# A change to a kernel

A Trainium2 kernel in raw Bass. Each change is traced through the code before it is run; then its result is given, and at the end why.

## The inputs

From the reference program:

~~~python
kernel_name = 'mk_adj_resnorm_d1_adj_r2_ba96ea'
_drawn_inputs = setup_inputs
def setup_inputs(seed: int=0):
    np.random.seed(seed)
    _w = jnp.asarray
    def _rec_inputs():
        import jax
        import jax.numpy as jnp
        _gk = jax.random.key(seed)
        x = 7.22e-05 + 1 * jax.random.normal(jax.random.fold_in(_gk, 1), (128, 64, 512), jnp.float32)
        _a = jax.random.bernoulli(jax.random.fold_in(_gk, 2), 0.0625, (64, 64))
        _a = jnp.logical_or(_a, jnp.eye(64, dtype=bool))
        _af = _a.astype(jnp.float32)
        adj = _af
        return (x, adj)
    x, adj = _rec_inputs()
    def _L0_gnn_setup():
        import jax, jax.numpy as jnp
        import numpy as np
        EPS = 1e-08
        def _row_stochastic_causal(A, causal_mask):
            A = A * causal_mask
            deg = jnp.maximum(A.sum(axis=-1, keepdims=True), EPS)
            return A / deg
        key = jax.random.key(seed)
        k = jax.random.split(key, 5)
        B, N, D = (4, 1024, 512)
        s = 1.0 / np.sqrt(D)
        h = jax.random.normal(k[0], (B, N, D), dtype=jnp.float32)
        W_lang = jax.random.normal(k[1], (D, D), dtype=jnp.float32) * s
        W_grav = jax.random.normal(k[2], (D, D), dtype=jnp.float32) * s
        W_V = jax.random.normal(k[3], (D, D), dtype=jnp.float32) * s
        W_O = jax.random.normal(k[4], (D, D), dtype=jnp.float32) * s
        causal_mask = jnp.tril(jnp.ones((N, N), dtype=jnp.float32))
        gate_logit = jnp.zeros((), jnp.float32)
        log_sigma = jnp.zeros((), jnp.float32)
        return {'h': h, 'causal_mask': causal_mask, 'W_lang': W_lang, 'W_grav': W_grav, 'W_V': W_V, 'W_O': W_O, 'gate_logit': gate_logit, 'log_sigma': log_sigma}
    _L0_gnn_all = _L0_gnn_setup()
    _L0_gnn_in = {k: v for k, v in _L0_gnn_all.items() if k in ('W_lang', 'W_grav', 'W_V', 'W_O', 'gate_logit', 'log_sigma')}
    del _L0_gnn_all
    return {'x': x, 'adj': adj, 'L0_gnn_W_lang': _L0_gnn_in['W_lang'], 'L0_gnn_W_grav': _L0_gnn_in['W_grav'], 'L0_gnn_W_V': _L0_gnn_in['W_V'], 'L0_gnn_W_O': _L0_gnn_in['W_O'], 'L0_gnn_gate_logit': _L0_gnn_in['gate_logit'], 'L0_gnn_log_sigma': _L0_gnn_in['log_sigma']}
def setup_inputs(seed=0):
    import zlib
    import numpy as np
    out = dict(_drawn_inputs(seed))
    spreads = {}
    factors = {}
    for name, (base, spread) in spreads.items():
        noise = np.random.default_rng([zlib.crc32(name.encode()), seed]).standard_normal(out[name].shape)
        drawn = base * np.exp(spread * noise) if base else spread * noise
        out[name] = jnp.asarray(drawn.astype(out[name].dtype))
    for name, factor in factors.items():
        out[name] = (out[name] * factor).astype(out[name].dtype)
    return out
~~~

## The kernel

This version passes the check below. Parts that the changes do not touch are left out, as marked.

~~~python
from contextlib import ExitStack
import concourse.bass as bass
from concourse import mybir
from concourse.alu_op_type import AluOpType as ALU
ACT = mybir.ActivationFunctionType
F32 = mybir.dt.float32
F32R = mybir.dt.float32r
AX_X = mybir.AxisListType.X
P = 128
EPS_DEG = 1e-8
EPS_LN = 1e-5
LANG, GRAV = 0, 1
def adj_resnorm(nc, x, adj, w_lang, w_grav, w_v, w_o, gate_logit, log_sigma, out):
    NGRAPH, N, D = x.shape
    DC = D // P
    TILES = 4
    ROWS = TILES * P
    GROUPS = NGRAPH * N // ROWS
    RING = 4
# ... lines 20 to 26 stand in the diff
    x_rows = x.rearrange("(g t a) n d -> g t (a n) d", t=TILES, a=2)
    out_rows = out.rearrange("(g t a) n d -> g t (a n) d", t=TILES, a=2)
    AHEAD = SETUP_JOBS
    def first_job(g):
        return AHEAD + OJOBS if isinstance(g, int) and g == 0 else g * JOBS + AHEAD
    def first_hi(g):
        return g * HI_JOBS + (SETUP_JOBS + TJOBS)
    with ExitStack() as ctx:
        def sb(name, shape, dt=F32):
            return ctx.enter_context(nc.sbuf_tensor(name, shape, dt))
        def sem(name):
            return ctx.enter_context(nc.semaphore(name))
        ring = [ctx.enter_context(nc.psum_tensor(f"ring{i}", [P, 512], F32)) for i in range(RING)]
        gram = ctx.enter_context(nc.psum_tensor("gram", [P, TILES, 2, P], F32))
        trans = ctx.enter_context(nc.psum_tensor("trans", [P, TILES, P], F32))
        spread_ps = ctx.enter_context(nc.psum_tensor("spread_ps", [P, TILES, 2, N], F32))
# ... lines 43 to 55 left out
        minus_half = sb("minus_half", [P, TILES])
        plus_half = sb("plus_half", [P, TILES])
        ln_eps = sb("ln_eps", [P, TILES])
        w_rows = [sb(f"w_rows{i}", [P, DC, D]) for i in range(4)]
        u_hi = sb("u_hi", [P, 2, DC, D], F32R)
        u_lo = sb("u_lo", [P, 2, DC, D], F32R)
        c_hi = sb("c_hi", [P, DC, D], F32R)
        c_lo = sb("c_lo", [P, DC, D], F32R)
        xs = [sb(f"x{i}", [P, TILES, D]) for i in range(2)]
        hT_hi = [sb(f"hT_hi{i}", [P, DC, ROWS], F32R) for i in range(2)]
        hT_lo = [sb(f"hT_lo{i}", [P, DC, ROWS], F32R) for i in range(2)]
        yT_hi = sb("yT_hi", [P, DC, 2, ROWS], F32R)
        yT_lo = sb("yT_lo", [P, DC, 2, ROWS], F32R)
        v_hi = sb("v_hi", [P, TILES, D], F32R)
        v_lo = sb("v_lo", [P, TILES, D], F32R)
        w_hi = [yT_hi[:, :, i, :] for i in range(2)] + [v_hi[:, :, :]]
        w_lo = [yT_lo[:, :, i, :] for i in range(2)] + [v_lo[:, :, :]]
        woT_hi, woT_lo = hT_hi[1], hT_lo[1]
        raw, sym, att, att_s = (w_rows[0][:, i, :].rearrange("p (t w m) -> p t w m", w=2, m=N) for i in range(DC))
        diag = w_rows[1][:, 0, :].rearrange("p (t w m) -> p t w m", w=2, m=N)
        lang0, dist, expd = (w_rows[1][:, 1, i * TILES * N:(i + 1) * TILES * N].rearrange("p (t m) -> p t m", m=N)
                             if i < 2 else
                             w_rows[1][:, 2, 0:TILES * N].rearrange("p (t m) -> p t m", m=N) for i in range(3))
# ... lines 79 to 87 left out
        deg = sb("deg", [P, TILES, 2])
        deg_r = sb("deg_r", [P, TILES, 2])
        factor = sb("factor", [P, TILES, 2])
# ... lines 91 to 101 stand in the diff
        w_hi_ready = sem("w_hi_ready")
        w_lo_ready = sem("w_lo_ready")
# ... lines 104 to 109 stand in the diff
        sigma_exp = sem("sigma_exp")
        ring_filled = sem("ring_filled")
        hi_written = sem("hi_written")
        ring_drained = sem("ring_drained")
        gram_filled = sem("gram_filled")
# ... lines 115 to 134 left out
        kT_hi_ready = sem("kT_hi_ready")
        kT_lo_ready = sem("kT_lo_ready")
        stats_ready = sem("stats_ready")
# ... lines 138 to 143 stand in the diff
        def own(a, graph, *index):
            return a[(slice(graph * N, (graph + 1) * N), *index, slice(graph * N, (graph + 1) * N))]
        def groups(eng, first, middle, last):
            first(0, 0)
            with eng.Fori(0, GROUPS // 2 - 1) as pair:
                middle(pair * 2 + 1, 1)
                middle(pair * 2 + 2, 0)
            last(GROUPS - 1, 1)
        block = ctx.enter_context(nc.Block())
        @block.sync
        def _(sp):
            for which, w in enumerate((w_lang, w_grav)):
                for e in range(DC):
                    sp.dma_start(w_rows[which][:, e, :], w[e * P:(e + 1) * P, :]).then_inc(w_loaded[which][e], 16)
            for t in range(TILES):
                sp.dma_start(xs[0][:, t, :], x_rows[0, t]).then_inc(x_loaded[0], 16)
            sp.dma_start(w_rows[3][:, :, :], w_o.rearrange("(c p) d -> p c d", p=P)).then_inc(wo_loaded, 16)
            sp.dma_start(w_rows[2][:, :, :], w_v.rearrange("(c p) d -> p c d", p=P)).then_inc(wv_loaded, 16)
            for t in range(TILES):
                sp.dma_start(xs[1][:, t, :], x_rows[1, t]).then_inc(x_loaded[1], 16)
            def load(g, par):
                for t in range(TILES):
# ... lines 166 to 181 stand in the diff
            pool.memset(ident[:, :], 0.0).then_inc(consts, 1)
            pool.memset(same_graph[:, :].bitcast(F32), 0.0).then_inc(consts, 1)
            pool.memset(kmat[:, :, :], 0.0).then_inc(consts, 1)
            pool.memset(minus_half[:, :], -0.5).then_inc(consts, 1)
            pool.memset(plus_half[:, :], 0.5).then_inc(consts, 1)
            pool.memset(ln_eps[:, :], EPS_LN).then_inc(consts, 1)
            pool.memset(least_sum[:, :, :], EPS_DEG).then_inc(consts, 1)
            pool.wait_ge(consts, 7)
            pool.affine_select(out=ident[:, :], in_=ident[:, :], compare_op=ALU.not_equal, fill=1.0,
                               base=0, pattern=[[-1, P]], channel_multiplier=1).then_inc(consts, 1)
# ... lines 192 to 199 left out
            pool.tensor_tensor(mask[:, :], adj_own[:, :], not_eye[:, :], ALU.mult).then_inc(consts, 1)
            pool.wait_ge(scalars, 8)
            def norms(g):
                pool.wait_ge(diag_ready, g * 2 + 2)
                pool.tensor_tensor(exp_bias[:, :], norm2[:, :, GRAV], exponent_scale[:, :],
                                   ALU.mult).then_inc(cols_ready, 1)
                pool.tensor_scalar(clamped[:, :], norm2[:, :, LANG], EPS_DEG * EPS_DEG, None,
                                   ALU.max).then_inc(clamp_ready, 1)
                pool.tensor_copy(cols[:, :, GRAV], norm2[:, :, GRAV]).then_inc(cols_ready, 1)
                pool.wait_ge(clamp_ready, g + 1)
                pool.tensor_tensor(cols[:, :, LANG], clamped[:, :], minus_half[:, :],
                                   ALU.pow).then_inc(cols_ready, 1)
                pool.tensor_tensor(norm[:, :], clamped[:, :], plus_half[:, :], ALU.pow).then_inc(norm_ready, 1)
# ... lines 213 to 249 stand in the diff
                            last = pe.matmul(u_banks[which][i][:, i * P:], w[a][:, e, i * P:(i + 1) * P], w[b][:, e, i * P:],
                                             start=(e == 0 and n == 0), stop=(e == DC - 1 and n == 2))
                        if e == DC - 1:
# ... lines 253 to 260 stand in the diff
                    last.then_inc(ring_filled, 1)
# ... lines 262 to 274 stand in the diff
                                            xs[par][:, t, c * P:(c + 1) * P], ident[:, :])
                    last.then_inc(ring_filled, 1)
            def z_job(job, k, par):
                which, j = divmod(k, DC)
                take(job + k)
                pairs = []
                for i in range(j + 1):
# ... lines 282 to 306 stand in the diff
                    last = pe.transpose(trans[:, t, :], raw[:, t, :, :].rearrange("p w m -> p (w m)"), ident[:, :])
                last.then_inc(rawT_filled, 1)
            def spread(g):
                pe.wait_ge(cols_d_ready, g * 2 + 2)
                for part in range(2):
                    last = pe.matmul(spread_ps[:, :, :, :].rearrange("p t w m -> p (t w m)"), same_graph[:, :],
                                     cols_d[:, part].rearrange("p t w m -> p (t w m)"),
                                     start=(part == 0), stop=(part == 1))
                last.then_inc(spread_filled, 1)
            def k_transposes(g):
                pe.wait_ge(k_ready, g * 2 + 2)
                for t in range(TILES):
                    last = pe.transpose(trans[:, t, :], kmat[:, t, :], ident[:, :])
                last.then_inc(kT_filled, 1)
            def out_jobs(job, off, g):
                pe.wait_ge(kT_lo_ready, g + 1)
                for t in range(TILES):
                    take(job + (off + t))
                    split3(ring[(off + t) % RING][:, :],
                           [(kT_hi[:, t, :], kT_lo[:, t, :], v_hi[:, t, :], v_lo[:, t, :])]).then_inc(ring_filled, 1)
            def turn(g, par, post=True, ahead=True):
                job = first_job(g)
                for k in range(ZJOBS):
                    z_job(job, k, par)
                grams(job, g, par, post)
                off = ZJOBS
# ... lines 333 to 357 stand in the diff
            def hi(job, dst, src, scale=1.0):
                act.wait_ge(ring_filled, job + 1)
                act.activation(dst, src, ACT.Copy, scale=scale).then_inc(hi_written, 1)
            def z_hi(job, k):
                which, j = divmod(k, DC)
                hi(job + k, yT_hi[:, j, which, :], ring[k % RING][:, :])
            def exps(g):
                act.wait_ge(dist_ready, g + 1)
                for t in range(TILES):
                    act.activation(expd[:, t, :], dist[:, t, :], ACT.Exp, bias=exp_bias[:, t:t + 1],
                                   scale=scal[:, 7:8]).then_inc(exp_ready, 1)
# ... lines 369 to 374 stand in the diff
            def turn(g, par, post=True, ahead=True):
                job = first_job(g)
                z_hi(job, 0)
# ... lines 378 to 386 stand in the diff
                for b in range(2):
                    act.wait_ge(gram_filled, g * 2 + (b + 1))
                    tiles = slice(2 * b, 2 * b + 2)
                    for a in range(2):
                        act.activation(raw[a * N:(a + 1) * N, tiles, :, :], own(gram, a, tiles, slice(0, 2)),
# ... lines 392 to 404 stand in the diff
                    act.activation(w_hi[which][:, e, :], w_rows[which][:, e, :], ACT.Copy).then_inc(w_hi_ready, 1)
# ... lines 406 to 432 stand in the diff
                dve.wait_ge(hi_written, count)
                dve.tensor_tensor(dst, src, hi_part.bitcast(F32), ALU.subtract).then_inc(ring_drained, 1)
            def z_lo(base, k):
                which, j = divmod(k, DC)
                lo(base + (k + 1), yT_lo[:, j, which, :], ring[k % RING][:, :], yT_hi[:, j, which, :])
            def symmetric(g):
                dve.wait_ge(diag_ready, g * 2 + 2)
                dve.wait_ge(rawT_filled, g + 1)
                for a in range(2):
                    rows = slice(a * N, (a + 1) * N)
                    for w in range(2):
                        dve.tensor_tensor(sym[rows, :, w, :], trans[w * N:(w + 1) * N, :, rows],
                                          raw[rows, :, w, :], ALU.add).then_inc(sym_ready, 1)
                dve.wait_ge(sym_ready, g * 4 + 4)
                dve.scalar_tensor_tensor(out=lang0[:, :, :], in0=sym[:, :, LANG, :], scalar=0.0,
                                         in1=over_tiles(mask), op0=ALU.max, op1=ALU.mult).then_inc(lang0_ready, 1)
            def diagonals(g):
                dve.wait_ge(raw_copied, g * 4 + 4)
                dve.scalar_tensor_tensor(out=diag[:, :, :, :].rearrange("p t w m -> p (t w) m"),
                                         in0=raw[:, :, :, :].rearrange("p t w m -> p (t w) m"), scalar=2.0,
# ... lines 453 to 458 stand in the diff
                dve.wait_ge(cols_ready, g * 3 + 3)
                dve.tensor_copy(cols_r[:, 0], cols[:, :, :]).then_inc(cols_r_ready, 1)
                dve.wait_ge(cols_r_ready, g * 2 + 1)
                dve.tensor_tensor(cols_r[:, 1], cols[:, :, :], cols_r[:, 0].bitcast(F32),
                                  ALU.subtract).then_inc(cols_r_ready, 1)
                dve.wait_ge(cols_r_ready, g * 2 + 2)
                for part in range(2):
                    dve.tensor_tensor(cols_d[:, part].rearrange("p t w m -> p (t w) m"),
                                      ident_own[:, :].rearrange("p (t m) -> p t m", t=1)
                                      .to_broadcast([P, 2 * TILES, N]),
                                      cols_r[:, part].bitcast(F32).rearrange("p t (w m) -> p (t w) m", m=1)
                                      .to_broadcast([P, 2 * TILES, N]), ALU.mult).then_inc(cols_d_ready, 1)
            def distances(g):
                dve.wait_ge(spread_filled, g + 1)
                dve.scalar_tensor_tensor(out=dist[:, :, :], in0=sym[:, :, GRAV, :], scalar=-2.0,
                                         in1=spread_ps[:, :, GRAV, :], op0=ALU.mult,
                                         op1=ALU.add).then_inc(dist_ready, 1)
                dve.wait_ge(lang0_ready, g + 1)
                dve.tensor_tensor(att[:, :, LANG, :], lang0[:, :, :], spread_ps[:, :, LANG, :],
                                  ALU.mult).then_inc(lang_ready, 1)
            def gravity(g):
                dve.wait_ge(exp_ready, g * TILES + TILES)
                dve.scalar_tensor_tensor(out=att[:, :, GRAV, :], in0=expd[:, :, :], scalar=1.0,
                                         in1=over_tiles(mask), op0=ALU.min, op1=ALU.mult).then_inc(grav_ready, 1)
                dve.wait_ge(grav_ready, g + 1)
                dve.wait_ge(lang_ready, g + 1)
                dve.tensor_reduce(rowsum[:, :, :], att[:, :, :, :], AX_X, ALU.add).then_inc(sums_ready, 1)
                dve.wait_ge(norm_ready, g * 2 + 2)
                dve.wait_ge(sums_ready, g * 2 + 1)
                dve.tensor_tensor(deg[:, :, :], rowsum[:, :, :], least_sum[:, :, :], ALU.max).then_inc(sums_ready, 1)
                dve.wait_ge(sums_ready, g * 2 + 2)
                dve.reciprocal(deg_r[:, :, :], deg[:, :, :]).then_inc(factor_ready, 1)
                dve.wait_ge(factor_ready, g * 2 + 1)
                dve.tensor_tensor(factor[:, :, :], deg_r[:, :, :], w_pair[:, :, :],
                                  ALU.mult).then_inc(factor_ready, 1)
            def combine(g):
                dve.wait_ge(factor_ready, g * 2 + 2)
                dve.tensor_tensor(att_s[:, :, :, :].rearrange("p t w m -> p (t w) m"),
                                  att[:, :, :, :].rearrange("p t w m -> p (t w) m"),
                                  factor[:, :, :].rearrange("p t (w m) -> p (t w) m", m=1)
                                  .to_broadcast([P, 2 * TILES, N]), ALU.mult).then_inc(scaled_ready, 1)
                dve.wait_ge(scaled_ready, g + 1)
                for a in range(2):
                    rows = slice(a * N, (a + 1) * N)
                    dve.tensor_tensor(own(kmat, a, slice(0, TILES)), att_s[rows, :, LANG, :],
                                      att_s[rows, :, GRAV, :], ALU.add).then_inc(k_ready, 1)
            def kT_lo_part(g):
                dve.wait_ge(kT_hi_ready, g + 1)
                dve.tensor_tensor(kT_lo[:, :, :], trans[:, :, :], kT_hi[:, :, :].bitcast(F32),
# ... lines 508 to 527 stand in the diff
            def turn(g, par, post=True, ahead=True):
                job = first_job(g)
                base = first_hi(g)
                z_lo(base, 0)
                if post:
                    distances(g - 1)
                z_lo(base, 1)
                z_lo(base, 2)
                if post:
                    gravity(g - 1)
                z_lo(base, 3)
                if post:
                    combine(g - 1)
                for k in range(DC, ZJOBS):
                    z_lo(base, k)
# ... lines 543 to 584 stand in the diff
                    dve.tensor_tensor(w_lo[which][:, e, :], w_rows[which][:, e, :],
                                      w_hi[which][:, e, :].bitcast(F32), ALU.subtract).then_inc(w_lo_ready, 1)
            dve.wait_ge(consts, 8)
# ... lines 588 to 591 left out
            dve.tensor_scalar(scal[:, 4:5], scal[:, 2:3], 1.0, None, ALU.add).then_inc(scalars, 1)
            dve.tensor_tensor(scal[:, 6:7], scal[:, 3:4], scal[:, 3:4], ALU.mult).then_inc(scalars, 1)
# ... lines 594 to 597 left out
            dve.tensor_scalar(scal[:, 7:8], scal[:, 8:9], -0.5, None, ALU.mult).then_inc(scalars, 1)
            dve.tensor_copy(w_pair[:, :, 0], scal[:, 5:6].to_broadcast([P, TILES])).then_inc(scalars, 1)
            dve.wait_ge(scalars, 6)
            dve.tensor_scalar(w_pair[:, :, 1], w_pair[:, :, 0], -1.0, 1.0, ALU.mult, ALU.add).then_inc(scalars, 1)
# ... lines 602 to 611 stand in the diff
                    if i < DC - 1:
# ... lines 613 to 642 stand in the diff
    import numpy as _np
    import concourse.bacc as _bacc
# ... lines 645 to 659 left out
~~~

## The check

Each version is built for the chip and then run in the instruction-level simulator with its race detector on. The run must end, and the outputs must be finite and agree with the reference within bounds. A version can fail by a data race, a semaphore race, a deadlock, NaN or inf, wrong values, a read of memory that it has not written, or a refusal by the build. The simulator fills memory that was never written with NaN and refuses most reads of bytes that still belong to an earlier tile.

## Change 1, to the kernel above

~~~diff
--- before.py
+++ after.py
@@ -20,7 +20,7 @@
     ZJOBS, VJOBS, TJOBS, OJOBS = 2 * DC, TILES, DC, TILES
     JOBS = ZJOBS + VJOBS + TJOBS + OJOBS
     HI_JOBS = ZJOBS + VJOBS + TJOBS
-    U_JOB, WOT_JOB, XT0_JOB, C_JOB = 0, 2 * DC, 3 * DC, 3 * DC + TJOBS
+    U_JOB, WOT_JOB, XT0_JOB, C_JOB = (0, 2 * DC + TJOBS), DC, 2 * DC, 3 * DC + TJOBS
     SETUP_JOBS = 2 * DC + DC + DC
     assert ROWS == 512 and P == 2 * N and D == 512 and JOBS % RING == 0 and SETUP_JOBS % RING == 0
     assert GROUPS % 2 == 0 and GROUPS >= 4
@@ -91,11 +91,13 @@
         kmat = sb("kmat", [P, TILES, P])
         kT_hi = sb("kT_hi", [P, TILES, P], F32R)
         kT_lo = sb("kT_lo", [P, TILES, P], F32R)
-        res = sb("res", [P, TILES, D])
+        res = w_rows[2:4]
         stats = sb("stats", [P, TILES, 6])
         moments = sb("moments", [P, TILES, 2])
         var_eps = sb("var_eps", [P, TILES])
+        minus_mean = sb("minus_mean", [P, TILES])
         rstd = sb("rstd", [P, TILES])
+        shift = sb("shift", [P, TILES])
         w_loaded = [[sem(f"w_loaded{i}_{e}") for e in range(DC)] for i in range(2)]
         wv_loaded = sem("wv_loaded")
         wo_loaded = sem("wo_loaded")
@@ -104,6 +106,7 @@
         small_loaded = sem("small_loaded")
         x_loaded = [sem(f"x_loaded{i}") for i in range(2)]
         out_stored = sem("out_stored")
+        warm_up_ready = sem("warm_up_ready")
         consts = sem("consts")
         own_ready = sem("own_ready")
         scalars = sem("scalars")
@@ -138,6 +141,7 @@
         moments_ready = sem("moments_ready")
         var_ready = sem("var_ready")
         rstd_ready = sem("rstd_ready")
+        shift_ready = sem("shift_ready")
         out_ready = sem("out_ready")
         def over_tiles(a):
             return a[:, :].rearrange("p (t m) -> p t m", t=1).to_broadcast([P, TILES, N])
@@ -166,16 +170,16 @@
                     sp.wait_ge(ring_drained, first_job(g) + (ZJOBS + t + 1))
                     src = x_rows[bass.ds(g + 1, 1), t].rearrange("g p d -> (g p) d")
                     sp.dma_start(xs[1 - par][:, t, :], src).then_inc(x_loaded[1 - par], 16)
-            def store(g):
+            def store(g, par):
                 for t in range(TILES):
                     sp.wait_ge(out_ready, g * TILES + (t + 1))
                     dst = out_rows[bass.ds(g, 1), t].rearrange("g p d -> (g p) d")
-                    sp.dma_start(dst, res[:, t, :]).then_inc(out_stored, 16)
+                    sp.dma_start(dst, res[par][:, t, :]).then_inc(out_stored, 16)
             def turn(g, par):
                 load(g, par)
-                store(g - 1)
-            groups(sp, lambda g, par: None, turn, lambda g, par: store(g - 1))
-            store(GROUPS - 1)
+                store(g - 1, 1 - par)
+            groups(sp, lambda g, par: None, turn, lambda g, par: store(g - 1, 1 - par))
+            store(GROUPS - 1, 1)
             sp.wait_ge(out_stored, 16 * TILES * GROUPS)
         @block.gpsimd
         def _(pool):
@@ -213,37 +217,47 @@
                 pool.wait_ge(norm_ready, g * 2 + 1)
                 pool.tensor_tensor(least_sum[:, :, LANG], norm[:, :], least_sum[:, :, GRAV],
                                    ALU.mult).then_inc(norm_ready, 1)
-            def deviations(g):
-                pool.wait_ge(moments_ready, g * TILES + TILES)
-                pool.tensor_tensor(var_eps[:, :], moments[:, :, 1], ln_eps[:, :], ALU.add).then_inc(var_ready, 1)
-                pool.wait_ge(var_ready, g + 1)
-                pool.tensor_tensor(rstd[:, :], var_eps[:, :], minus_half[:, :], ALU.pow).then_inc(rstd_ready, 1)
+            def deviations(count, n, tiles):
+                pool.wait_ge(moments_ready, count)
+                pool.tensor_tensor(var_eps[:, tiles], moments[:, tiles, 1], ln_eps[:, tiles],
+                                   ALU.add).then_inc(var_ready, 1)
+                pool.tensor_scalar(minus_mean[:, tiles], moments[:, tiles, 0], -1.0, None,
+                                   ALU.mult).then_inc(var_ready, 1)
+                pool.wait_ge(var_ready, n * 2 + 2)
+                pool.tensor_tensor(rstd[:, tiles], var_eps[:, tiles], minus_half[:, tiles],
+                                   ALU.pow).then_inc(rstd_ready, 1)
+                pool.wait_ge(rstd_ready, n + 1)
+                pool.tensor_tensor(shift[:, tiles], minus_mean[:, tiles], rstd[:, tiles],
+                                   ALU.mult).then_inc(shift_ready, 1)
             def turn(g, par):
+                deviations(g * TILES, g - 1, slice(0, TILES))
                 norms(g)
-                deviations(g - 1)
-            groups(pool, lambda g, par: norms(g), turn, turn)
+            def last_turn(g, par):
+                norms(g)
+                deviations(g * TILES, g - 1, slice(0, TILES))
+            groups(pool, lambda g, par: norms(g), turn, last_turn)
+            pool.wait_ge(out_ready, (GROUPS - 1) * TILES)
             for t in range(TILES):
-                pool.wait_ge(moments_ready, (GROUPS - 1) * TILES + t + 1)
-                pool.tensor_tensor(var_eps[:, t:t + 1], moments[:, t, 1:2], ln_eps[:, t:t + 1],
-                                   ALU.add).then_inc(var_ready, 1)
-                pool.wait_ge(var_ready, GROUPS + t)
-                pool.tensor_tensor(rstd[:, t:t + 1], var_eps[:, t:t + 1], minus_half[:, t:t + 1],
-                                   ALU.pow).then_inc(rstd_ready, 1)
+                deviations((GROUPS - 1) * TILES + t + 1, GROUPS - 1 + t, slice(t, t + 1))
         @block.tensor
         def _(pe):
             def take(job):
                 if not (isinstance(job, int) and job < RING):
                     pe.wait_ge(ring_drained, job - (RING - 1))
-            def split3(psum, pairs):
+            def split3(psum, pairs, first=True, final=True):
                 n = 0
                 for a_hi, a_lo, b_hi, b_lo in pairs:
                     for a, b in ((a_hi, b_hi), (a_hi, b_lo), (a_lo, b_hi)):
                         n += 1
-                        last = pe.matmul(psum, a, b, start=(n == 1), stop=(n == 3 * len(pairs)))
+                        last = pe.matmul(psum, a, b, start=(first and n == 1), stop=(final and n == 3 * len(pairs)))
                 return last
-            def set_up_u(which):
+            def warm_up(n):
+                pe.wait_ge(warm_up_ready, 1)
+                for _ in range(n):
+                    pe.matmul(gram[:, 0, :, :], hT_hi[1][:, 0, 0:P], hT_hi[1][:, 0, 0:2 * P], start=True, stop=True)
+            def set_up_u(which, chunks):
                 w = (w_hi[which], w_lo[which])
-                for e in range(DC):
+                for e in chunks:
                     pe.wait_ge(w_lo_ready, which * DC + e + 1)
                     for i in range(DC):
                         for n, (a, b) in enumerate(((0, 0), (0, 1), (1, 0))):
@@ -253,8 +267,8 @@
                             last.then_inc(ring_filled, 1)
             def set_up_woT():
                 pe.wait_ge(wo_loaded, 16)
-                pe.wait_ge(ring_drained, DC)
                 for f in range(DC):
+                    take(WOT_JOB + f)
                     for e in range(DC):
                         last = pe.transpose(ring[f][:, e * P:(e + 1) * P],
                                             w_rows[3][:, e, f * P:(f + 1) * P], ident[:, :])
@@ -262,13 +276,13 @@
             def set_up_c():
                 pe.wait_ge(w_lo_ready, 3 * DC)
                 for i in range(DC):
-                    take(C_JOB + i)
+                    pe.wait_ge(ring_drained, XT0_JOB + i + 1)
                     rows = slice(i * P, (i + 1) * P)
                     split3(ring[i][:, :], [(w_hi[2][:, f, rows], w_lo[2][:, f, rows], woT_hi[:, f, :], woT_lo[:, f, :])
                                            for f in range(DC)]).then_inc(ring_filled, 1)
-            def x_transposes(job, off, g, par):
+            def x_transposes(job, off, g, par, chunks):
                 pe.wait_ge(x_loaded[par], g * (8 * TILES) + 8 * TILES * (2 - par))
-                for c in range(DC):
+                for c in chunks:
                     take(job + (off + c))
                     for t in range(TILES):
                         last = pe.transpose(ring[(off + c) % RING][:, t * P:(t + 1) * P],
@@ -282,25 +296,34 @@
                     pairs.append((u_hi[:, which, i, j * P:(j + 1) * P], u_lo[:, which, i, j * P:(j + 1) * P],
                                   hT_hi[par][:, i, :], hT_lo[par][:, i, :]))
                 split3(ring[k % RING][:, :], pairs).then_inc(ring_filled, 1)
+            def v_part(off, t, par, chunks):
+                tile = slice(t * P, (t + 1) * P)
+                return split3(ring[off % RING][:, :],
+                              [(hT_hi[par][:, c, tile], hT_lo[par][:, c, tile], c_hi[:, c, :], c_lo[:, c, :])
+                               for c in chunks], first=(chunks[0] == 0), final=(chunks[-1] == DC - 1))
             def v_job(job, off, t, par):
                 take(job + off)
+                v_part(off, t, par, range(DC)).then_inc(ring_filled, 1)
+            def gram_part(t, par, chunks):
                 tile = slice(t * P, (t + 1) * P)
-                split3(ring[off % RING][:, :],
-                       [(hT_hi[par][:, c, tile], hT_lo[par][:, c, tile], c_hi[:, c, :], c_lo[:, c, :])
-                        for c in range(DC)]).then_inc(ring_filled, 1)
+                for c in chunks:
+                    for n, (a, b) in enumerate(((hT_hi, yT_hi), (hT_hi, yT_lo), (hT_lo, yT_hi))):
+                        last = pe.matmul(gram[:, t, :, :], a[par][:, c, tile], b[:, c, :, tile],
+                                         start=(c == 0 and n == 0), stop=(c == DC - 1 and n == 2))
+                return last
             def grams(job, g, par, post):
-                for t in range(TILES):
-                    tile = slice(t * P, (t + 1) * P)
-                    for c in range(DC):
-                        if t == 0 and c == DC - 1 and post:
-                            k_transposes(g - 1)
-                        if t == 0:
-                            pe.wait_ge(ring_drained, job + (DC + 1 + c))
-                        for n, (a, b) in enumerate(((hT_hi, yT_hi), (hT_hi, yT_lo), (hT_lo, yT_hi))):
-                            last = pe.matmul(gram[:, t, :, :], a[par][:, c, tile], b[:, c, :, tile],
-                                             start=(c == 0 and n == 0), stop=(c == DC - 1 and n == 2))
-                    if t % 2:
-                        last.then_inc(gram_filled, 1)
+                early = range(DC - 1)
+                for c in early:
+                    pe.wait_ge(ring_drained, job + (DC + 1 + c))
+                    gram_part(0, par, (c,))
+                gram_part(2, par, early)
+                if post:
+                    k_transposes(g - 1)
+                pe.wait_ge(ring_drained, job + ZJOBS)
+                gram_part(0, par, (DC - 1,))
+                gram_part(1, par, range(DC)).then_inc(gram_filled, 1)
+                gram_part(2, par, (DC - 1,))
+                gram_part(3, par, range(DC)).then_inc(gram_filled, 1)
             def raw_transposes(g):
                 pe.wait_ge(raw_copied, g * 4 + 4)
                 for t in range(TILES):
@@ -333,25 +356,35 @@
                 if post:
                     out_jobs(job, off, g - 1)
                     off += OJOBS
-                v_job(job, off, 0, par)
-                raw_transposes(g)
-                v_job(job, off + 1, 1, par)
-                if not ahead:
+                if ahead:
+                    v_job(job, off, 0, par)
+                    raw_transposes(g)
+                    for t in range(1, TILES):
+                        v_job(job, off + t, t, par)
+                    x_transposes(job, off + VJOBS, g + 1, 1 - par, range(DC - 1))
                     spread(g)
-                v_job(job, off + 2, 2, par)
-                v_job(job, off + 3, 3, par)
-                if ahead:
-                    x_transposes(job, off + VJOBS, g + 1, 1 - par)
+                    x_transposes(job, off + VJOBS, g + 1, 1 - par, (DC - 1,))
+                else:
+                    raw_transposes(g)
+                    v_job(job, off, 0, par)
+                    v_job(job, off + 1, 1, par)
                     spread(g)
+                    v_job(job, off + 2, 2, par)
+                    take(job + (off + 3))
+                    v_part(off + 3, 3, par, range(DC // 2))
+                    k_transposes(g)
+                    v_part(off + 3, 3, par, range(DC // 2, DC)).then_inc(ring_filled, 1)
+            warm_up(16)
+            set_up_u(LANG, range(DC))
+            set_up_u(GRAV, range(DC // 2))
             pe.wait_ge(consts, 8)
-            set_up_u(LANG)
-            set_up_u(GRAV)
             set_up_woT()
-            x_transposes(XT0_JOB, 0, 0, 0)
+            set_up_u(GRAV, range(DC // 2, DC - 1))
+            x_transposes(XT0_JOB, 0, 0, 0, range(DC))
+            set_up_u(GRAV, (DC - 1,))
             set_up_c()
             pe.wait_ge(own_ready, 4)
             groups(pe, lambda g, par: turn(g, par, post=False), turn, lambda g, par: turn(g, par, ahead=False))
-            k_transposes(GROUPS - 1)
             out_jobs(GROUPS * JOBS + (AHEAD - TJOBS), 0, GROUPS - 1)
         @block.scalar
         def _(act):
@@ -369,6 +402,10 @@
             def kT_hi_part(g):
                 act.wait_ge(kT_filled, g + 1)
                 act.activation(kT_hi[:, :, :], trans[:, :, :], ACT.Copy).then_inc(kT_hi_ready, 1)
+            def normalise_tile(count, t, par):
+                act.wait_ge(shift_ready, count)
+                act.activation(res[par][:, t, :], res[par][:, t, :], ACT.Identity, bias=shift[:, t:t + 1],
+                               scale=rstd[:, t:t + 1]).then_inc(out_ready, 1)
             def v_his(job, off, tiles):
                 for t in tiles:
                     hi(job + (off + t), v_hi[:, t, :], ring[(off + t) % RING][:, :])
@@ -378,9 +415,7 @@
                 z_hi(job, 1)
                 if post:
                     exps(g - 1)
-                z_hi(job, 2)
-                z_hi(job, 3)
-                for k in range(DC, ZJOBS):
+                for k in range(2, ZJOBS):
                     z_hi(job, k)
                 if post:
                     kT_hi_part(g - 1)
@@ -392,13 +427,26 @@
                                        ACT.Copy).then_inc(raw_copied, 1)
                 off = ZJOBS + (OJOBS if post else 0)
                 if ahead:
-                    v_his(job, off, range(TILES))
+                    if post:
+                        v_his(job, off, (0, 1))
+                        for t in (0, 1):
+                            normalise_tile(g, t, 1 - par)
+                        v_his(job, off, (2,))
+                        for t in (2, 3):
+                            normalise_tile(g, t, 1 - par)
+                        v_his(job, off, (3,))
+                    else:
+                        v_his(job, off, range(TILES))
                     for c in range(DC):
                         hi(job + (off + VJOBS + c), hT_hi[1 - par][:, c, :], ring[(off + c) % RING][:, :])
                 else:
                     v_his(job, off, (0, 1))
                     exps(g)
-                    v_his(job, off, (2, 3))
+                    v_his(job, off, (2,))
+                    kT_hi_part(g)
+                    v_his(job, off, (3,))
+                    for t in range(TILES):
+                        normalise_tile(g, t, 1 - par)
             for which in range(2):
                 for e in range(DC):
                     act.wait_ge(w_loaded[which][e], 16)
@@ -406,27 +454,29 @@
             act.wait_ge(small_loaded, 64)
             act.activation(scal[:, 2:3], scal[:, 0:1], ACT.Exp, scale=-1.0).then_inc(sigma_exp, 1)
             act.activation(scal[:, 3:4], scal[:, 1:2], ACT.Exp).then_inc(sigma_exp, 1)
-            for which in range(2):
+            def u_his(which):
                 for i in range(DC):
                     bank = u_banks[which][i]
-                    act.wait_ge(ring_filled, U_JOB + which * DC + i + 1)
+                    act.wait_ge(ring_filled, U_JOB[which] + i + 1)
                     a = act.activation(u_hi[:, which, i, i * P:(i + 1) * P], bank[:, i * P:(i + 1) * P],
                                        ACT.Copy, scale=0.5)
                     if i < DC - 1:
                         a = act.activation(u_hi[:, which, i, (i + 1) * P:], bank[:, (i + 1) * P:], ACT.Copy)
                     a.then_inc(hi_written, 1)
-                if which == LANG:
-                    act.wait_ge(wv_loaded, 16)
-                    for e in range(DC):
-                        act.activation(w_hi[2][:, e, :], w_rows[2][:, e, :], ACT.Copy).then_inc(w_hi_ready, 1)
+            u_his(LANG)
             for f in range(DC):
                 hi(WOT_JOB + f, woT_hi[:, f, :], ring[f][:, :])
+            act.wait_ge(wv_loaded, 16)
+            for e in range(DC):
+                act.activation(w_hi[2][:, e, :], w_rows[2][:, e, :], ACT.Copy).then_inc(w_hi_ready, 1)
             for c in range(DC):
                 hi(XT0_JOB + c, hT_hi[0][:, c, :], ring[c][:, :])
+            u_his(GRAV)
             for i in range(DC):
                 hi(C_JOB + i, c_hi[:, i, :], ring[i][:, :])
             groups(act, lambda g, par: turn(g, par, post=False), turn, lambda g, par: turn(g, par, ahead=False))
-            kT_hi_part(GROUPS - 1)
+            for t in range(TILES):
+                normalise_tile(GROUPS + t, t, 1)
         @block.vector
         def _(dve):
             def lo(count, dst, src, hi_part):
@@ -453,6 +503,7 @@
                                          in1=ident_own[:, :].rearrange("p (t m) -> p t m", t=1)
                                          .to_broadcast([P, 2 * TILES, N]),
                                          op0=ALU.mult, op1=ALU.mult).then_inc(diag_ready, 1)
+            def squared_norms(g):
                 dve.wait_ge(diag_ready, g * 2 + 1)
                 dve.tensor_reduce(norm2[:, :, :], diag[:, :, :, :], AX_X, ALU.add).then_inc(diag_ready, 1)
             def columns(g):
@@ -508,20 +559,13 @@
                                   ALU.subtract).then_inc(kT_lo_ready, 1)
             def residual_tile(job, off, t, par):
                 dve.wait_ge(ring_filled, job + (off + t + 1))
-                dve.tensor_tensor(res[:, t, :], ring[(off + t) % RING][:, :], xs[par][:, t, :],
+                dve.tensor_tensor(res[par][:, t, :], ring[(off + t) % RING][:, :], xs[par][:, t, :],
                                   ALU.add).then_inc(ring_drained, 1)
-            def statistics_tile(job, off, t):
+            def statistics_tile(job, off, t, par):
                 dve.wait_ge(ring_drained, job + (off + t + 1))
-                dve.bn_stats(stats[:, t, :], res[:, t, :]).then_inc(stats_ready, 1)
+                dve.bn_stats(stats[:, t, :], res[par][:, t, :]).then_inc(stats_ready, 1)
             def aggregate_tile(t):
                 dve.bn_aggr(moments[:, t, :], stats[:, t, :]).then_inc(moments_ready, 1)
-            def normalise_tile(t):
-                dve.tensor_scalar(res[:, t, :], res[:, t, :], moments[:, t, 0:1], rstd[:, t:t + 1],
-                                  ALU.subtract, ALU.mult).then_inc(out_ready, 1)
-            def normalise(g):
-                dve.wait_ge(rstd_ready, g + 1)
-                for t in range(TILES):
-                    normalise_tile(t)
             def v_los(base, off, tiles):
                 for t in tiles:
                     lo(base + (ZJOBS + t + 1), v_lo[:, t, :], ring[(off + t) % RING][:, :], v_hi[:, t, :])
@@ -543,42 +587,50 @@
                 off = ZJOBS
                 if post:
                     kT_lo_part(g - 1)
-                    if not isinstance(g, int) or g > 1:
-                        dve.wait_ge(out_stored, g * (16 * TILES) - 16 * TILES)
-                    for t in range(TILES):
-                        residual_tile(job, off, t, 1 - par)
                     if ahead:
                         for t in range(TILES):
-                            statistics_tile(job, off, t)
+                            residual_tile(job, off, t, 1 - par)
+                        for t in range(TILES):
+                            statistics_tile(job, off, t, 1 - par)
                         dve.wait_ge(stats_ready, g * TILES)
                     off += OJOBS
                 diagonals(g)
                 if post and ahead:
                     for t in range(TILES):
                         aggregate_tile(t)
-                v_los(base, off, (0,))
-                symmetric(g)
-                v_los(base, off, (1,))
-                columns(g)
+                squared_norms(g)
                 if ahead:
+                    v_los(base, off, (0,))
+                    symmetric(g)
+                    v_los(base, off, (1,))
+                    columns(g)
                     v_los(base, off, (2, 3))
                     for c in range(DC):
                         lo(base + (ZJOBS + VJOBS + c + 1), hT_lo[1 - par][:, c, :], ring[(off + c) % RING][:, :],
                            hT_hi[1 - par][:, c, :])
                     if post:
-                        normalise(g - 1)
+                        dve.wait_ge(out_stored, g * (16 * TILES))
                 else:
                     for t in range(TILES):
-                        statistics_tile(job, off - OJOBS, t)
+                        residual_tile(job, off - OJOBS, t, 1 - par)
+                    columns(g)
+                    symmetric(g)
+                    v_los(base, off, (0,))
+                    distances(g)
+                    v_los(base, off, (1,))
+                    for t in (0, 1):
+                        statistics_tile(job, off - OJOBS, t, 1 - par)
+                    gravity(g)
+                    combine(g)
+                    v_los(base, off, (2,))
+                    for t in (2, 3):
+                        statistics_tile(job, off - OJOBS, t, 1 - par)
                     dve.wait_ge(stats_ready, g * TILES)
                     for t in range(TILES):
                         aggregate_tile(t)
-                    distances(g)
-                    v_los(base, off, (2,))
-                    gravity(g)
-                    combine(g)
+                    kT_lo_part(g)
                     v_los(base, off, (3,))
-                    normalise(g - 1)
+            dve.memset(hT_hi[1][:, 0, 0:2 * P].bitcast(F32), 0.0).then_inc(warm_up_ready, 1)
             for which in range(2):
                 for e in range(DC):
                     dve.wait_ge(w_hi_ready, which * DC + e + 1)
@@ -602,10 +654,10 @@
             dve.wait_ge(scalars, 7)
             dve.tensor_copy(exponent_scale[:, :], scal[:, 7:8].to_broadcast([P, TILES])).then_inc(scalars, 1)
             dve.wait_ge(consts, 10)
-            for which in range(2):
+            def u_los(which):
                 for i in range(DC):
                     bank = u_banks[which][i]
-                    dve.wait_ge(hi_written, U_JOB + which * DC + i + 1)
+                    dve.wait_ge(hi_written, U_JOB[which] + i + 1)
                     d = dve.scalar_tensor_tensor(
                         out=u_lo[:, which, i, i * P:(i + 1) * P], in0=bank[:, i * P:(i + 1) * P], scalar=0.5,
                         in1=u_hi[:, which, i, i * P:(i + 1) * P].bitcast(F32), op0=ALU.mult, op1=ALU.subtract)
@@ -613,30 +665,26 @@
                         d = dve.tensor_tensor(u_lo[:, which, i, (i + 1) * P:], bank[:, (i + 1) * P:],
                                               u_hi[:, which, i, (i + 1) * P:].bitcast(F32), ALU.subtract)
                     d.then_inc(ring_drained, 1)
-                if which == LANG:
-                    for e in range(DC):
-                        dve.wait_ge(w_hi_ready, 2 * DC + e + 1)
-                        dve.tensor_tensor(w_lo[2][:, e, :], w_rows[2][:, e, :], w_hi[2][:, e, :].bitcast(F32),
-                                          ALU.subtract).then_inc(w_lo_ready, 1)
+            u_los(LANG)
             for f in range(DC):
                 lo(WOT_JOB + f + 1, woT_lo[:, f, :], ring[f][:, :], woT_hi[:, f, :])
+            for e in range(DC):
+                dve.wait_ge(w_hi_ready, 2 * DC + e + 1)
+                dve.tensor_tensor(w_lo[2][:, e, :], w_rows[2][:, e, :], w_hi[2][:, e, :].bitcast(F32),
+                                  ALU.subtract).then_inc(w_lo_ready, 1)
             for c in range(DC):
                 lo(XT0_JOB + c + 1, hT_lo[0][:, c, :], ring[c][:, :], hT_hi[0][:, c, :])
+            u_los(GRAV)
             for i in range(DC):
                 lo(C_JOB + i + 1, c_lo[:, i, :], ring[i][:, :], c_hi[:, i, :])
             groups(dve, lambda g, par: turn(g, par, post=False), turn, lambda g, par: turn(g, par, ahead=False))
-            kT_lo_part(GROUPS - 1)
-            dve.wait_ge(out_stored, (GROUPS - 1) * 16 * TILES)
+            dve.wait_ge(var_ready, (GROUPS - 1) * 2)
+            last_job = GROUPS * JOBS + (AHEAD - TJOBS)
             for t in range(TILES):
-                residual_tile(GROUPS * JOBS + (AHEAD - TJOBS), 0, t, 1)
-                statistics_tile(GROUPS * JOBS + (AHEAD - TJOBS), 0, t)
+                residual_tile(last_job, 0, t, 1)
+                statistics_tile(last_job, 0, t, 1)
                 dve.wait_ge(stats_ready, (GROUPS - 1) * TILES + t + 1)
                 aggregate_tile(t)
-                if t > 0:
-                    dve.wait_ge(rstd_ready, GROUPS - 1 + t)
-                    normalise_tile(t - 1)
-            dve.wait_ge(rstd_ready, GROUPS - 1 + TILES)
-            normalise_tile(TILES - 1)
 _INS = ['x', 'adj', 'L0_gnn_W_lang', 'L0_gnn_W_grav', 'L0_gnn_W_V', 'L0_gnn_W_O',
         'L0_gnn_gate_logit', 'L0_gnn_log_sigma']
 def kernel(**inputs):
~~~

### Trace

1. The diff, in order.
 - Job table: `U_JOB` becomes (0, 12), `WOT_JOB` 4, `XT0_JOB` 8; `C_JOB` stays 16.
 - Buffers: `res` becomes `w_rows[2:4]`. `minus_mean`, `shift` and two semaphores are new.
 - SP: `store` picks `res[par]`.
 - Pool: `deviations` also makes `shift`. The middle turn is reordered, and the tail gains a wait on `out_ready`.
 - PE: warm-up into `gram`; setup of U split by chunk; `grams` reordered; `spread` moved; `k_transposes(15)` placed inside the last `v_job`.
 - ACT: takes over normalisation with `ACT.Identity`. Setup and last turn are reordered.
 - DVE: `squared_norms` split off, normalisation gone, `out_stored` wait moved, last turn reordered, warm-up memset added.

2. Constants: DC = TILES = RING = 4, ZJOBS 8, JOBS 20, HI_JOBS 16, AHEAD 16, GROUPS 16. `first_job(0)` = 20, `first_job(1)` = 36, `first_job(15)` = 316.

3. Do the setup counts match on three engines? PE fills LANG 1-4, woT 5-8, xT0 9-12, GRAV 13-16 (only chunk 3 increments), C 17-20. ACT runs `u_his(LANG)`, woT, xT0, `u_his(GRAV)`, C; DVE runs the same order of drains. `U_JOB[GRAV] + i + 1` = 13..16 matches.
 The ring waits: `take(4+f)` waits for drain 1+f, LANG's bank f. `take(8+c)` waits 5+c, woT. C waits 9+i, xT0. The first z job waits 17, which is C's bank 0 and implies `u_lo` complete. The old woT wait (drain 4) shows that LANG sat in the ring. The `u_banks` line is left out, but its mapping is unchanged.

4. Can setup deadlock? PE's early GRAV chunks need `w_lo_ready` 5 and 6, which DVE produces in its first loop. `w_lo[2]` now follows the woT lows. ACT writes `w_hi[2]` after the woT highs. PE needs it only in `set_up_c`. No cycle appears. The `consts` wait still precedes the first transpose, the first use of `ident` on PE.

5. Warm-up: who writes `hT_hi[1][:, 0, 0:2 * P]`? DVE's memset, then `warm_up_ready`; the bitcast memset form is already used for `same_graph`. ACT overwrites that place as `woT_hi` only after `ring_filled` 5, from later PE work, and matmuls complete in order by the Trainium skill's TensorE page. The `gram` output (256 columns, as a 2 by 128 view against a flat 256 operand) has equal size. It is never read, and GRAV's later `start=True` overwrites its bank. Whether the builder compares view ranks is not shown.

6. `res` aliases: `res[0]` is `w_rows[2]`, last read by ACT and DVE before `w_lo[2]`. `res[1]` is `w_rows[3]`, last read by PE before `ring_filled` 8. Residuals start in turn 1, later than both. Lines 79-87 are left out, so no other alias can be judged. Space shrinks.

7. `grams`: `gram` tiles are 1 KiB, so tiles 0,1 share one bank and 2,3 the next. The order is tile 0 chunks 0-2, tile 2 chunks 0-2, `k_transposes`, tile 0 chunk 3, tile 1, tile 2 chunk 3, tile 3. Does a start clear an open group? The PSUM page says `first_mm` clears the whole bank's bits. Tile 1 starts after tile 0 ends, and tile 3 after tile 2 ends; the open groups 0 and 2 lie in different banks. Each early chunk waits `job + (DC + 1 + c)`, its own GRAV low part. ACT reads bank 0 after `gram_filled` 2g+1 while PE writes bank 1. Sound.

8. Middle turn g (take 2): DVE aggregates to `moments_ready` 8, then `squared_norms`. Pool waits 8, and leaves `var_ready` 4, `rstd_ready` 2, `shift_ready` 2. ACT waits shift 2 and normalises `res[0]`. DVE ends the turn on `out_stored` 128. SP's `load(2)` needs only residual drains already issued, then `store(1)` follows. No cycle: ACT's normalisation needs moments, which precede DVE's v lows.
 Pool rewriting `rstd` and `shift` in the next turn needs moments 12, which follow DVE's wait on stored output, hence ACT's reads. `moments` reuse closes by the same chain.

9. `spread(g)` after three x transposes: the third `take` needs v job 3 drained. DVE does `columns` before those lows and needs no spread there; the next turn's `distances` is the first reader of it. Closed.

10. Last turn, job 316. DVE: kT lows of 14, `diagonals`, norms, residuals (drain 325-328), `columns`, `symmetric`, v0 (329), `distances`, v1, `gravity`, `combine`, v2, aggregates, `kT_lo_part(15)`, v3 (332).
 PE: out jobs, raw transposes, v0, v1, spread, v2, take(331) waiting for 328, half of v3, `k_transposes(15)` waiting for `k_ready` 32, other half.
 ACT: v highs 0 and 1, exps, v2, kT highs, v3, normalise. `combine` needs exps, which need `distances`, which need spread; none needs v3. Pool does `norms(15)` before waiting moments 60, so the degree chain proceeds. The split of v3 keeps start on its first product and stop on its last; the transpose lies in `trans`, another bank.

11. Is `kT_lo_ready` 16 now too early for `out_jobs(15)`, since v3's low follows it? `take(332 + t)` waits for drain 329+t, exactly v low t, and out job t reads only `v_lo[:, t, :]`. It closes with no slack. The `kmat` rewrite in `combine(15)` follows `kT_lo_part(14)`, which follows PE's transposes of it.

12. Tail: Pool waits `out_ready` 60 before rewriting `rstd` and `shift`; the last turn supplies it. n = 15+t gives `var_ready` 32+2t, rstd 16+t, shift 16+t; ACT waits 16+t. DVE's wait on `var_ready` 30 covers both Pool reads of `moments` before it is rewritten. `res[1]` of group 13 was stored before turn 14 ended.

13. Operands: ACTIVATE takes per-partition scale and bias by the ScalarE page, and rstd·res − mean·rstd equals the old normalisation. Pool ops touch SBUF only.

14. Nothing found fails. The riskiest new access is `out_jobs(15)` reading `v_lo` under `take`'s drain count, closed by `pe.wait_ge(ring_drained, job - (RING - 1))`. What remains is builder acceptance of the warm-up views and the left-out lines. The forecast is a pass.

Verdict before the run: it passes the check (chance of passing: 87 in 100).

### Result

The version passed the check.

## Why change 1 passed

A near version failed with a semaphore race:

~~~text
SemaphoreRace: SP (I-222) increments semaphore 115:out_stored from 896 to 912 and is not ordered after DVE (I-2561)'s wait for it >= 896, which can be met by SP (I-194) (incremented it to 848), SP (I-202) (incremented it to 864), SP (I-210) (incremented it to 880), SP (I-218) (incremented it to 896) and also by SP (I-202) (incremented it to 864), SP (I-210) (incremented it to 880), SP (I-218) (incremented it to 896) and this update: on hardware the wait may pass after either.
~~~

From that version to this one:

~~~diff
--- before.py
+++ after.py
@@ -504,4 +504,5 @@
                                          .to_broadcast([P, 2 * TILES, N]),
                                          op0=ALU.mult, op1=ALU.mult).then_inc(diag_ready, 1)
+            def squared_norms(g):
                 dve.wait_ge(diag_ready, g * 2 + 1)
                 dve.tensor_reduce(norm2[:, :, :], diag[:, :, :, :], AX_X, ALU.add).then_inc(diag_ready, 1)
@@ -588,6 +589,4 @@
                     kT_lo_part(g - 1)
                     if ahead:
-                        if par == 0:
-                            dve.wait_ge(out_stored, (g - 1) * (16 * TILES))
                         for t in range(TILES):
                             residual_tile(job, off, t, 1 - par)
@@ -595,9 +594,11 @@
                             statistics_tile(job, off, t, 1 - par)
                         dve.wait_ge(stats_ready, g * TILES)
-                        for t in range(TILES):
-                            aggregate_tile(t)
                     off += OJOBS
+                diagonals(g)
+                if post and ahead:
+                    for t in range(TILES):
+                        aggregate_tile(t)
+                squared_norms(g)
                 if ahead:
-                    diagonals(g)
                     v_los(base, off, (0,))
                     symmetric(g)
@@ -608,6 +609,7 @@
                         lo(base + (ZJOBS + VJOBS + c + 1), hT_lo[1 - par][:, c, :], ring[(off + c) % RING][:, :],
                            hT_hi[1 - par][:, c, :])
+                    if post:
+                        dve.wait_ge(out_stored, g * (16 * TILES))
                 else:
-                    diagonals(g)
                     for t in range(TILES):
                         residual_tile(job, off - OJOBS, t, 1 - par)
@@ -677,5 +679,4 @@
                 lo(C_JOB + i + 1, c_lo[:, i, :], ring[i][:, :], c_hi[:, i, :])
             groups(dve, lambda g, par: turn(g, par, post=False), turn, lambda g, par: turn(g, par, ahead=False))
-            dve.wait_ge(out_stored, (GROUPS - 2) * 16 * TILES)
             dve.wait_ge(var_ready, (GROUPS - 1) * 2)
             last_job = GROUPS * JOBS + (AHEAD - TJOBS)
~~~

The place most open to a break is the moved `out_stored` wait. The rule comes from the message: an increment that a wait did not count must be ordered after that wait or after the increments that the wait counted.

Each group adds 64. In turn g, DVE ends on `dve.wait_ge(out_stored, g * (16 * TILES))`, which is every store of groups 0 to g-1. Group g's first store needs `out_ready` g*4+1, hence ACT's normalisation, Pool's `shift` and `moments_ready`. DVE's `aggregate_tile` for group g comes in turn g+1, after that wait, so no later increment can meet it. The last such wait is 896 in turn 14. It also keeps group 15's residuals from overwriting `res[1]` before group 13 is stored.

The near version's tail had `dve.wait_ge(out_stored, (GROUPS - 2) * 16 * TILES)`, also 896. By then group 14's moments were already out in turn 15. SP could thus add 896 to 912 unordered with the wait, as the message says. The same number is safe at the end of turn 14 and racy in the tail. The DMA page of the Trainium skill describes the same danger: another transfer's increments can fill a count before the intended transfer has landed.

On a chip. No chip run of this version is shown, and a pass in the simulator leaves that open.

The trace in hindsight. Steps 8 and 12 came nearest: they found the wait and that group 13's `res[1]` was stored, but asked only about deadlock and buffer reuse. Whether a later store could meet the wait was never asked, and step 14 ranked another access as riskiest.

Step 8, "normalises `res[0]`": turn 2 has par 0, so `1 - par` gives `res[1]`. Step 9, "needs v job 3 drained": the take is job+off+6, which waits for job+off+3, v job 2 in the trace's own counting from 0.

Steps 3 and 5 guessed at `u_banks`, whose line is left out: LANG in the ring, GRAV over `gram`. The pass settles that the build accepts the warm-up views and that the setup order runs.

To carry over. When a wait on a DMA-counted semaphore is moved or its buffer doubled, check both that the old store has landed and that the next group's store cannot start until something issued after the wait, or until the stores that the wait counts have landed.
